# A change to a kernel

A Trainium2 kernel in raw Bass. Each change is traced through the code before it is run; then its result is given, and at the end why.

## The inputs

The reference program's inputs, by name, type and shape:

~~~text
x: float32 [32, 256, 128]
adj: float32 [32, 256, 256]
L0_gnn_epsilon: float32 []
L0_gnn_W1: float32 [128, 512]
L0_gnn_b1: float32 [512]
L0_gnn_rms_weight: float32 [512]
L0_gnn_W2: float32 [512, 128]
L0_gnn_b2: float32 [128]
L0_ffn_W_gat: float32 [128, 16]
L0_ffn_att_src: float32 [4, 4]
L0_ffn_att_dst: float32 [4, 4]
L0_ffn_b_gat: float32 [16]
L0_ffn_ln_gamma: float32 [16]
L0_ffn_ln_beta: float32 [16]
L0_ffn_W1: float32 [4, 128, 256]
L0_ffn_b1: float32 [4, 256]
L0_ffn_W2: float32 [4, 256, 128]
L0_ffn_b2: float32 [4, 128]
L0_ffn_edge_index: int32 [2, 524288]
~~~

## The kernel

This version passes the check below. Parts that the changes do not touch are left out, as marked.

~~~python
from contextlib import ExitStack
import concourse.bass as bass
from concourse import mybir
P = 128
GRAPHS, NODES, D = 32, 256, 128
H = 512
M = GRAPHS * NODES
TILES = M // P
EXPERTS, HEADS, F = 4, 4, 256
HK = HEADS * EXPERTS
EDGES = 524288
ECOLS = EDGES // P
ETILES = ECOLS + TILES
QUARTER = ECOLS // 4
# ... lines 15 to 31 stand in the diff
HC = H // P
FC = EXPERTS * F // P
GROUP, PAIR = 2 * P, 2
ARENA = 8 * OWNED * 2 + OWNED * ROW + 12 * OWNED
GROUPS = M // GROUP
KEPT = GROUPS // 4
EO = EXPERTS * D
BLOCK, SLOTS = 3, 4
BLOCKS = (GROUPS - KEPT) // BLOCK
VECTOR_BLOCKS = BLOCKS - 1
def build(nc, x, adj, eps, W1, b1, rms_w, W2, b2, W_gat, att_src, att_dst, b_gat, ln_g, ln_b,
          We1, be1, We2, be2, edges, out):
    fp32, i32, bf16 = mybir.dt.float32, mybir.dt.int32, mybir.dt.bfloat16
    ALU, ACT, AX = mybir.AluOpType, mybir.ActivationFunctionType, mybir.AxisListType
    ctx = ExitStack()
    with ctx:
        def sb(name, shape, dt=fp32):
            return ctx.enter_context(nc.sbuf_tensor("sb_" + name, shape, dt))
        def pb(name, shape, dt=fp32):
            return ctx.enter_context(nc.psum_tensor("ps_" + name, shape, dt))
        def sem(name):
            return ctx.enter_context(nc.semaphore(name))
        table = nc.dram_tensor("table", [M + 1, ROW], fp32, kind="Internal").ap()
        state = nc.dram_tensor("state", [M + 1, ROW], fp32, kind="Internal").ap()
        ident = sb("ident", [P, P])
        ones = sb("ones", [P, P])
# ... lines 58 to 71 left out
        we1 = sb("we1", [P, EXPERTS, F])
        be1_c = sb("be1_c", [P, FC])
        we2 = sb("we2", [P, FC, D])
        be2_r = sb("be2_r", [P, EO])
# ... lines 76 to 82 stand in the diff
                n = 1
                for k in shape:
                    n *= k
                words = n if dt in (fp32, i32) else (n + 1) // 2
                t = arena[:, take.at:take.at + words]
                take.at += words
                assert take.at <= ARENA, take.at
                t = t if dt == fp32 else t.bitcast(dt)
                letters = "abcd"[:len(shape)]
                if len(shape) > 1:
                    t = t.rearrange(f"p ({' '.join(letters)}) -> p {' '.join(letters)}",
                                    **{c: k for c, k in zip(letters[1:], shape[1:])})
                return t
            take.at = at
            return take
# ... lines 98 to 112 stand in the diff
        take = region(shared)
        xn = take([2, 2, D])
        adjT = take([2, 2, NODES])
        aggT = take([2, NODES])
# ... lines 117 to 119 left out
        assert take.at <= keys_at
        take = region(keys_at + ECOLS)
# ... lines 122 to 125 left out
        take = region(0)
        terms = take([8, OWNED])
        ow = take([2, HEADS, OWNED])
        own = take([OWNED])
        rows = take([OWNED, ROW])
        assert take.at == keys_at + ECOLS
        idxT = take([OWNED], i32)
        dloT = take([OWNED], bf16)
        take.at += OWNED // 2
        parts_at = take.at
        bi = take([OWNED], i32)
        bw = take([8, OWNED])
        def parts_in(at):
            return region(at)([CHUNKS, BATCH, 3, ROW], bf16)
        part_words = CHUNKS * BATCH * 3 * ROW // 2
# ... lines 141 to 147 stand in the diff
        srcs = take([ETILES], i32)
        dsts = take([ETILES], i32)
        take = region(0)
        hh = [take([FC, GROUP]) for _ in range(2)]
        eo = take([2, PAIR, EO])
        assert take.at <= 2 * 8 * OWNED
        eo_back = region(ARENA - SLOTS * BLOCK * PAIR * EO)([SLOTS, BLOCK * PAIR, EO])
        eo_kept = x2nT[:, :].rearrange("p (t c) -> p t c", c=EO)
        iota_lo = sb("iota_lo", [P, P, FB], bf16)
# ... lines 157 to 173 stand in the diff
        mv = sb("mv", [P, 2, 2, 2])
        var = sb("var", [P, 6])
        root = sb("root", [P, 6])
# ... lines 177 to 180 left out
        idx = sb("idx", [P, 2], i32)
# ... lines 182 to 191 left out
        sidx = sb("sidx", [P, 1], i32)
        late = sb("late", [P, 2 * TILES * (ROW + HK)])
        agg = late[:, 0:TILES * ROW].rearrange("p (t c) -> p t c", c=ROW)
        odd = late[0:OWN, TILES * ROW:2 * TILES * ROW].rearrange("p (t c) -> p t c", c=ROW)
        gf = late[:, 2 * TILES * ROW:TILES * (2 * ROW + HK)].rearrange("p (t c) -> p t c", c=HK)
        gw = late[:, TILES * (2 * ROW + HK):].rearrange("p (t c) -> p t c", c=HK)
# ... lines 198 to 203 stand in the diff
                  for k in range(2)]
        hot = [late[:, 2 * TILES * ROW:2 * TILES * ROW + CHUNKS * OWN * BATCH // 2].bitcast(bf16)
               .rearrange("p (c n b) -> p c n b", c=CHUNKS, b=BATCH), hot_over_terms]
        iota_batch = w1[:, 0:OWN * BATCH // 2].bitcast(bf16).rearrange("p (n b) -> p n b", b=BATCH)
# ... lines 208 to 219 left out
        bank_S = ps_four[:, 3, :]
# ... lines 221 to 224 left out
        ps_B = bank_O[:, 2 * D:2 * D + 2 * ROW]
        ps_F = bank_O[:, 0:TILES]
        ps_R, ps_X = bank_S[:, 0:NODES], bank_S[:, NODES:2 * NODES]
# ... lines 228 to 240 stand in the diff
                 "eq_ready", "as_in_psum", "mnew_ready", "ee_ready", "vals_ready", "sum_in_psum", "newrow_ready",
                 "setup_chain", "edge_chain", "gate_chain", "comb_chain", "ln1_stats", "ln1_mv", "ln2_stats",
                 "ln2_mv", "ms_ready", "newton", "root_ready", "rb_in_psum", "rb_ready", "gate_newton", "agg_in",
                 "gates_e", "gates_exp", "gates_ready", "hh_in_psum", "hh_ready", "eo_in_psum", "eo_used",
                 "combined", "others_combined", "sum_chain", "gated", "iota_done", "zero_done"]
# ... lines 246 to 253 stand in the diff
        out_stored = [sem(f"out_stored{p}") for p in range(2)]
        eo_stored = [sem(f"eo_stored{p}") for p in range(2)]
        quarter_loaded = [sem(f"quarter_loaded{k}") for k in range(4)]
        eo_loaded = [sem(f"eo_loaded{k}") for k in range(SLOTS)]
# ... lines 258 to 262 left out
        tab_t = table[0:M, :].rearrange("(g u q) c -> g q u c", u=2, q=P)
        FIRST, LOOP_FROM, LOOP_TO, END = -2, 6, GRAPHS - 2, GRAPHS + 5
        def piped(eng, step):
            for i in range(FIRST, LOOP_FROM):
                step(i, i % 2)
            with eng.Fori(LOOP_FROM // 2, LOOP_TO // 2) as j:
# ... lines 269 to 272 left out
        def on(i, lag):
            return not isinstance(i, int) or 0 <= i - lag < GRAPHS
        def some(eng, semaphore, value, most=GRAPHS):
            if not isinstance(value, int):
# ... lines 277 to 279 left out
        def alone(eng):
            eng.wait_ge(s["pool_const"], 2)
        def half(i, p):
            return (i - p) // 2 if isinstance(i, int) else (i - p) >> 1
        def batch_rows(k):
            return rows.rearrange("p (c n) v -> p c n v", c=CHUNKS)[:, :, k * BATCH:(k + 1) * BATCH, :]
# ... lines 286 to 290 left out
        def _(sp):
# ... lines 292 to 311 left out
                (lnb_r[:, :], ln_b[None, :].to_broadcast([P, HK])),
            ):
                with nc.allow_non_contiguous_dma(reason="small constants"):
# ... lines 315 to 323 stand in the diff
                    some(sp, x_loaded[p], 16 * half(i + 2, p), None)
                    sp.dma_start(xs[:, bass.ds(2 * (i + 2), 2), :], x_t[bass.ds(i + 2, 1), :, :, :][0]).then_inc(x_loaded[p], 16)
                if on(i, -1):
                    some(sp, s["adjT_in_psum"], i)
                    sp.dma_start(adjs[:, q, :, :], adj_t[bass.ds(i + 1, 1), :, :, :][0]).then_inc(adj_loaded[q], 16)
                if on(i, 5):
# ... lines 330 to 338 stand in the diff
                sp.dma_start(a_dst[:, :, :], table[0:M, HEADS:2 * HEADS].rearrange("(t q) c -> q t c", q=P)).then_inc(s["last_loaded"], 16)
            sp.dma_start(last_node[:, :], table[M - 1:M, :].to_broadcast([P, ROW])).then_inc(s["last_loaded"], 16)
            def ostore(g, p):
                sp.wait_ge(s["eo_used"], PAIR * g + PAIR)
                sp.dma_start(out_g[bass.ds(g, 1), :, :][0], eo[:, p, :, :].rearrange("p k c -> p (k c)")).then_inc(eo_stored[p], 16)
            with sp.Fori(0, (GROUPS - KEPT) // 2) as j:
# ... lines 345 to 347 left out
            sp.dma_start(agg[OWN:P, :, :], odd[:, :, :]).then_inc(s["odd_moved"], 16)
            sp.wait_ge(s["redo_ready"], 1)
            again = sp.value_load(redo[0:1, 0:1], min_val=0, max_val=1)
            with sp.If(again > 0):
                sp.wait_ge(s["sorted_over"], 1)
                sp.dma_start(srcs[:, 0:ECOLS], edges[0, :].rearrange("(p c) -> p c", p=P)).then_inc(s["edges_loaded"], 16)
                sp.dma_start(dsts[:, 0:ECOLS], edges[1, :].rearrange("(p c) -> p c", p=P)).then_inc(s["edges_loaded"], 16)
                sp.dma_start(table[M:M + 1, :], zrow[0:1, :]).then_inc(s["state_init"], 16)
                sp.dma_start(state[M:M + 1, :], st0[0:1, :]).then_inc(s["state_init"], 16)
# ... lines 357 to 360 left out
                sp.dma_start(agg[:, :, :], state[0:M, :].rearrange("(t q) c -> q t c", q=P)).then_inc(s["agg_in"], 16)
            def rstore(g, n, signal):
                sp.dma_start(out_t[bass.ds(g, n), :, :, :].rearrange("g q u d -> q g u d"),
                             xs[:, bass.ds(PAIR * g, PAIR * n), :].rearrange("q (g u) d -> q g u d", g=n)).then_inc(signal, 16)
# ... lines 365 to 378 left out
            for p in range(2):
                sp.wait_ge(eo_stored[p], 16 * (GROUPS - KEPT) // 2)
                sp.wait_ge(tb_stored[p], 16 * GRAPHS // 2)
        @block.gpsimd
        def _(pool):
            pool.memset(ident[:, :], 0.0).then_inc(s["const_a"], 1)
            pool.memset(ones[:, :], 1.0).then_inc(s["const_a"], 1)
            pool.wait_ge(s["const_a"], 2)
            pool.affine_select(out=ident[:, :], in_=ident[:, :], compare_op=ALU.not_equal, fill=1.0,
                               base=0, pattern=[[-1, P]], channel_multiplier=1).then_inc(s["pool_const"], 1)
            pool.affine_select(out=lower[:, :], in_=ones[:, :], compare_op=ALU.is_gt, fill=0.0,
                               base=0, pattern=[[-1, P]], channel_multiplier=1).then_inc(s["pool_const"], 1)
# ... lines 391 to 450 stand in the diff
                pool.wait_ge(s["sorted_over"], 1)
                pool.iota(srcs[:, ECOLS:ETILES], pattern=[[P, TILES]], base=0, channel_multiplier=1).then_inc(s["iota_done"], 1)
                pool.iota(dsts[:, ECOLS:ETILES], pattern=[[P, TILES]], base=0, channel_multiplier=1).then_inc(s["iota_done"], 1)
                pool.wait_ge(s["state_init"], 16 * (TILES + 2))
                last_row = pool.to_reg(M)
                def gather(rows, source, column, signal):
                    pool.indirect_dma_start(rows[:, :], None, source, bass.IndirectOffsetOnAxis(ap=idx[:, column:column + 1], axis=0),
                                            bounds_check=last_row, oob_is_err=False).then_inc(signal, 16)
                def edge_tile(t, p):
                    done, indices = pool.to_reg(t + 1), pool.to_reg(2 * t + 2)
                    alone(pool)
                    pool.wait_ge(s["idx_ready"], indices)
                    gather(srow, table, 0, src_in[p])
                    gather(drow, table, 1, dst_in[p])
                    gather(strow, state, 1, state_in[p])
                    alone(pool)
                    pool.wait_ge(s["newrow_ready"], done)
                    pool.indirect_dma_start(state, bass.IndirectOffsetOnAxis(ap=sidx[:, 0:1], axis=0), newrow[:, :], None,
                                            bounds_check=last_row, oob_is_err=False).then_inc(row_stored[p], 16)
                with pool.Fori(0, ETILES // 2) as j:
# ... lines 471 to 482 left out
        def _(pe):
            pe.wait_ge(s["pool_const"], 2)
            pe.wait_ge(s["weights"], 16 * 16)
            def step(i, p):
                q = 1 - p
                if on(i, 0):
                    pe.wait_ge(adj_loaded[p], 16 * half(i, p) + 16)
                    some(pe, s["adjT_ready"], i)
                    for nt in range(2):
                        for mt in range(2):
                            last = nc.tensor.transpose(ps_T[:, mt, nt * P:(nt + 1) * P],
                                                       adjs[:, p, nt, mt * P:(mt + 1) * P], ident[:, :])
                    last.then_inc(s["adjT_in_psum"], 1)
# ... lines 496 to 504 left out
                if on(i, 1):
                    pe.wait_ge(s["aggT_ready"], i)
# ... lines 507 to 509 left out
                    last.then_inc(s["h_in_psum"], 1)
                if on(i, 0):
                    pe.wait_ge(s["xn_ready"], i + 1)
                    pe.wait_ge(s["adjT_ready"], i + 1)
                    some(pe, s["aggT_ready"], i)
# ... lines 515 to 518 left out
                    last.then_inc(s["aggT_in_psum"], 1)
                if on(i, 3):
# ... lines 521 to 523 left out
                    for nt in range(2):
                        nc.tensor.matmul(ps_O[:, nt, :], ones[0:1, :], b2_r[:, :], start=True, stop=False)
# ... lines 526 to 529 left out
                if on(i, 2):
# ... lines 531 to 533 left out
                    for u in range(2):
                        last = nc.tensor.matmul(ps_R[:, u * P:(u + 1) * P], root[:, 2 + u:3 + u].to_broadcast([P, P]),
                                                ident[:, :], start=True, stop=True)
                    last.then_inc(s["rb_in_psum"], 1)
                if on(i, 4):
                    pe.wait_ge(s["x2n_ready"], i - 3)
                    some(pe, s["x2nT_ready"], i - 4)
                    for u in range(2):
                        last = nc.tensor.transpose(ps_X[:, u * P:(u + 1) * P], x2n[:, p, u, :], ident[:, :])
                    last.then_inc(s["x2nT_in_psum"], 1)
                if on(i, 1):
                    pe.wait_ge(s["sq_ready"], i)
                    some(pe, s["ms_ready"], i + 3, None)
                    some(pe, s["aggT_ready"], i + 1)
                    for u in range(2):
                        for c in range(HC):
# ... lines 550 to 555 stand in the diff
                for k in range(2):
                    last = nc.tensor.transpose(halfH[c][:, k * P:(k + 1) * P], bw[:, k, c * P:(c + 1) * P], ident[:, :])
                last.then_inc(s["idx_in_psum"], 1)
            obank = [bank_T[:, :], bank_A[:, :]]
            pe.wait_ge(s["idx_done"], CHUNKS)
            def experts(g, p, outs):
                def counts(b):
                    pe.wait_ge(s["hot_built"], 4 * g + b + 1)
                    for c in range(FB):
                        last = nc.tensor.matmul(ps_F, hot_lo[b % 2][:, :, c], hot_hi[b % 2][:, :, c],
                                                start=(isinstance(g, int) and g + b + c == 0),
                                                stop=(isinstance(g, int) and g == GROUPS - 1 and b == 3 and c == FB - 1))
                    last.then_inc(s["hot_used"], 1)
                more = not isinstance(g, int) or g < GROUPS
                for k in range(PAIR):
                    if more:
                        for e in (2 * k, 2 * k + 1):
                            some(pe, s["hh_ready"], 4 * g + e - 3, None)
                            for c in range(2):
                                last = nc.tensor.matmul(halfH[e][:, c * GROUP:(c + 1) * GROUP], we1[:, e, c * P:(c + 1) * P],
                                                        x2nT[:, bass.ds(g * GROUP, GROUP)], start=True, stop=True)
# ... lines 577 to 591 left out
            with pe.Fori(2, GROUPS // 2 - 1) as j:
# ... lines 593 to 595 left out
            experts(GROUPS - 1, 1, True)
            experts(GROUPS, 0, True)
            pe.wait_ge(s["eo_used"], TILES)
            pe.wait_ge(s["far_added"], 1)
# ... lines 600 to 606 stand in the diff
                    last = nc.tensor.transpose(banks[n % 8][:, c * P:(c + 1) * P], rows[:, c * P:(c + 1) * P, n], ident[:, :])
                last.then_inc(s["terms_in_psum"], 1)
            for k in range(2 * HEADS):
                pe.wait_ge(s["back_ready"], 1)
# ... lines 611 to 613 left out
                for c in range(CHUNKS):
                    last = nc.tensor.transpose(banks[k][:, c * P:(c + 1) * P], wt[:, c * P:(c + 1) * P], ident[:, :])
                last.then_inc(s["back_in_psum"], 1)
            for k in range(P // BATCH):
# ... lines 618 to 621 left out
                for b in range(BATCH):
                    at = b % 4 * 3 * ROW
                    for c in range(CHUNKS):
                        last = nc.tensor.matmul(sums[k % 2][0:OWN, b // 4, at:at + 3 * ROW], hot[k % 2][:, c, :, b],
# ... lines 626 to 629 left out
            with pe.If(again > 0):
                def edge_tile(t, p, j):
                    pe.wait_ge(s["dstf_ready"], t + 1)
                    pe.wait_ge(src_in[p], 16 * j + 16)
                    nc.tensor.matmul(bank_T[:, 0:P], dstf[:, 0:1].to_broadcast([P, P]), ident[:, :], start=True, stop=True)
                    for h in range(HEADS):
                        last = nc.tensor.matmul(halfH[0][:, h * P:(h + 1) * P], srow[:, h:h + 1].to_broadcast([P, P]),
                                                ident[:, :], start=True, stop=True)
                    last.then_inc(s["as_in_psum"], 1)
                    pe.wait_ge(s["vals_ready"], t + 1)
                    nc.tensor.matmul(bank_S[:, 0:ACC], eq[:, :], vals[:, :], start=True, stop=True).then_inc(s["sum_in_psum"], 1)
                with pe.Fori(0, ETILES // 2) as j:
# ... lines 642 to 644 left out
        def _(act):
            for c in range(4):
                act.wait_ge(s["valid_ready"], c + 1)
# ... lines 648 to 653 stand in the diff
                q = 1 - p
                if on(i, 1):
                    act.wait_ge(s["h_in_psum"], i)
                    some(act, s["ss_in_psum"], i - 2)
                    for c in range(HC):
                        last = nc.scalar.activation(sq[:, q, c, :], ps_H[:, q, c, :], ACT.Square, bias=b1_c[:, c:c + 1])
                    last.then_inc(s["sq_ready"], 1)
                if on(i, 0):
                    act.wait_ge(s["aggT_in_psum"], i + 1)
                    some(act, s["h_in_psum"], i - 1)
                    nc.scalar.activation(aggT[:, p, :], ps_A, ACT.Identity).then_inc(s["aggT_ready"], 1)
                if on(i, 2):
# ... lines 666 to 668 left out
                    nc.scalar.activation(rb[:, :], ps_R, ACT.Identity).then_inc(s["rb_ready"], 1)
                if on(i, 4):
                    act.wait_ge(s["x2nT_in_psum"], i - 3)
                    some(act, s["tb_in_psum"], i - 5)
                    nc.scalar.activation(x2nTc[:, p, :], ps_X, ACT.Identity)
                    nc.scalar.activation(x2nT[:, bass.ds((i - 4) * NODES, NODES)], ps_X,
                                         ACT.Identity).then_inc(s["x2nT_ready"], 1)
                if on(i, 2):
                    act.wait_ge(s["u_ready"], i - 1)
                    some(act, s["o_in_psum"], i - 3)
                    for c in range(HC):
                        last = nc.scalar.activation(ss[:, p, c, :], uu[:, p, c, :], ACT.Silu, scale=rms_c[:, c:c + 1])
                    last.then_inc(s["s_ready"], 1)
            piped(act, step)
            def experts(g, p):
                some(act, s["eo_in_psum"], 2 * g - 2, None)
                for e in range(EXPERTS):
                    act.wait_ge(s["hh_in_psum"], 4 * g + e + 1)
                    for c in range(2):
                        last = nc.scalar.activation(hh[p][:, 2 * e + c, :], halfH[e][:, c * GROUP:(c + 1) * GROUP], ACT.Gelu,
                                                    bias=be1_c[:, 2 * e + c:2 * e + c + 1])
# ... lines 690 to 692 left out
            with act.Fori(1, GROUPS // 2) as j:
                experts(2 * j, 0)
                experts(2 * j + 1, 1)
            for n in range(8):
                act.wait_ge(s["terms_in_psum"], n + 1)
                nc.scalar.activation(terms[:, n, :], banks[n][:, 0:OWNED], ACT.Identity).then_inc(s["terms_ready"], 1)
            act.wait_ge(s["exp_in"], 1)
            nc.scalar.activation(terms[:, 0:HEADS, :], terms[:, 0:HEADS, :], ACT.Exp).then_inc(s["exp_done"], 1)
            for k in range(HEADS, 2 * HEADS):
                act.wait_ge(s["back_in_psum"], k + 1)
                nc.scalar.activation(rows[:, :, k], banks[k][:, 0:OWNED], ACT.Identity).then_inc(s["weights_back"], 1)
            for k in range(HEADS):
                nc.scalar.activation(rows[:, :, k], banks[k][:, 0:OWNED], ACT.Identity).then_inc(s["maxima_back"], 1)
            act.wait_ge(s["maxima_back"], HEADS)
            act.wait_ge(s["vals_made"], 1)
            def hi(k):
                if k >= 3:
                    act.wait_ge(s["agg_in_psum"], k - 2)
                nc.scalar.activation(parts[k % 3][:, :, :, 0, :], batch_rows(k), ACT.Identity).then_inc(s["hi_ready"], 1)
            hi(0)
            hi(1)
            for k in range(P // BATCH):
                act.wait_ge(s["rem_ready"], k + 1)
                nc.scalar.activation(parts[k % 3][:, :, :, 1, :], batch_rows(k), ACT.Identity).then_inc(s["mid_ready"], 1)
                if k + 2 < P // BATCH:
                    hi(k + 2)
            act.wait_ge(s["merge_in"], 1)
            nc.scalar.activation(agg[:, :, 0:HEADS], agg[:, :, 0:HEADS], ACT.Exp)
            nc.scalar.activation(far_e[:, :, :], far_e[:, :, :], ACT.Exp).then_inc(s["merge_exp"], 1)
            act.wait_ge(s["redo_ready"], 1)
# ... lines 723 to 741 left out
        def _(dve):
            V = nc.vector
            prep_n = [0]
            def plink(ins):
                prep_n[0] += 1
                ins.then_inc(s["prep"], 1)
                dve.wait_ge(s["prep"], prep_n[0])
            w = [work[:, k, :] for k in range(3)]
            for c in range(4):
                dve.wait_ge(quarter_loaded[c], 32)
                at = slice(c * QUARTER, (c + 1) * QUARTER)
                kc = keys.rearrange("p g n -> p (g n)")[:, at].bitcast(i32)
                sc_, dc, vc = src[:, at], dst[:, at], valid[:, c, :]
                V.tensor_scalar(vc, dc, float(M), None, ALU.is_lt).then_inc(s["valid_ready"], 1)
                dve.wait_ge(s["valid_ready"], c + 1)
                plink(V.scalar_tensor_tensor(w[1], sc_, float(M - 1), vc, ALU.is_lt, ALU.mult))
                V.tensor_tensor(w[0], sc_, w[1], ALU.mult)
                plink(V.tensor_tensor(w[2], vc, w[1], ALU.subtract))
                plink(V.scalar_tensor_tensor(w[2], dc, float(K_FAR), w[2], ALU.add, ALU.mult))
                V.scalar_tensor_tensor(dc, dc, float(K_REAL), w[1], ALU.add, ALU.mult)
                plink(V.tensor_tensor(w[2].bitcast(i32), w[2], w[0], ALU.add))
                plink(V.scalar_tensor_tensor(kc, dc, 13, w[2].bitcast(i32), ALU.logical_shift_left, ALU.bitwise_or))
            sorts = [0]
            def top(sources, outs, passes):
                for n in range(passes):
                    marks = []
                    for x_, o in zip(sources, outs):
                        V.max(o[:, 8 * n:8 * n + 8], x_).then_inc(s["sorted_"], 1)
                        sorts[0] += 1
                        marks.append(sorts[0])
                    for x_, o, mark in zip(sources, outs, marks):
                        dve.wait_ge(s["sorted_"], mark)
                        V.match_replace(x_, o[:, 8 * n:8 * n + 8], x_, 0.0).then_inc(s["sorted_"], 1)
                        sorts[0] += 1
                    dve.wait_ge(s["sorted_"], sorts[0])
            def take_keys(first, past):
                for g in range(0, ECOLS // SEG, 4):
                    top([keys[:, g + u, :] for u in range(4)], [lev1[:, g + u, first:past] for u in range(4)], (past - first) // 8)
            take_keys(0, REAL1)
            first_real = 2.0 ** -125
            assert K_REAL << 13 == 1 << 24
            plink(V.scalar_tensor_tensor(real1, lev1[:, :, 0:REAL1], first_real, lev1[:, :, 0:REAL1], ALU.is_ge, ALU.mult))
# ... lines 784 to 806 stand in the diff
                ins.then_inc(s["setup_chain"], 1)
                dve.wait_ge(s["setup_chain"], setup[0])
            dve.wait_ge(s["weights"], 16 * 16)
            dve.wait_ge(s["pool_const"], 2)
            link1(V.memset(epsI[:, :], 0.0))
            for k in (0, 3):
                link1(V.tensor_scalar(epsI[:, k * P:(k + 1) * P], ident[:, :], eps_c[:, 0:1], None, ALU.mult))
# ... lines 814 to 821 left out
            def mean_var(k, n, src, stats, mvs):
# ... lines 823 to 825 left out
                alone(dve)
# ... lines 827 to 830 left out
            def rsqrt(name, v, y, w, scratch, count, fillers=()):
# ... lines 832 to 838 left out
                chain(V.tensor_scalar(y.bitcast(i32), v.bitcast(i32), 1, None, ALU.logical_shift_right))
                V.tensor_scalar(w, v, -0.5, None, ALU.mult)
                chain(V.tensor_scalar(y.bitcast(i32), y.bitcast(i32), -1.0, float(0x5F3759DF), ALU.mult, ALU.add))
# ... lines 842 to 847 left out
                assert n[0] == NEWTON_LINKS and not fillers
# ... lines 849 to 852 left out
            def step(i, p):
                q = 1 - p
                peeled = isinstance(i, int)
                if on(i, 0):
                    dve.wait_ge(s["adjT_in_psum"], i + 1)
                    if peeled:
                        some(dve, s["aggT_in_psum"], i - 1)
                    V.tensor_tensor(adjT[:, p, :, :].rearrange("p a b -> p (a b)"), bank_T[:, :], epsI[:, :], ALU.add).then_inc(s["adjT_ready"], 1)
# ... lines 861 to 876 left out
                        V.tensor_copy(tb[:, q, :, :], ps_B.rearrange("p (u c) -> p u c", u=2)).then_inc(s["tb_ready"], 1)
# ... lines 878 to 907 left out
                if on(i, -1):
                    if peeled:
                        some(dve, s["aggT_in_psum"], i)
                    for u in range(2):
                        last = V.tensor_scalar(xn[:, q, u, :], tiles(i + 1)[u], mv[:, q, u, 0:1], root[:, u:u + 1], ALU.subtract, ALU.mult)
                    last.then_inc(s["xn_ready"], 1)
                if on(i, 3):
                    xg = xs[:, bass.ds(2 * (i - 3), 2), :]
# ... lines 916 to 924 left out
                if on(i, 3):
                    alone(dve)
                    dve.wait_ge(s["x1_ready"], i - 2)
                    mean_var("ln2", i - 2, tiles(i - 3), st2, mv2[:, q, :, :])
            piped(dve, step)
            def slink(ins):
                own_n[0] += 1
# ... lines 932 to 938 stand in the diff
            top([blev1[:, GROUP_B2 * u:GROUP_B2 * (u + 1), :].rearrange("p a b -> p (a b)") for u in range(4)],
                [blev2[:, u * KEEP_B2:(u + 1) * KEEP_B2] for u in range(4)], KEEP_B2 // 8)
            slink(V.tensor_copy(blev2[:, 4 * KEEP_B2:4 * KEEP_B2 + OWN], self_keys[:, :].bitcast(fp32)))
            index, dlo, self_, nself, empty, lastw, nlast, tmp = (bw[:, k, :] for k in range(8))
            for c in range(CHUNKS):
                at = slice(c * P, (c + 1) * P)
                top([blev2], [own[:, at]], P // 8)
                ki = own[:, at].bitcast(i32)
                V.tensor_scalar(bi[:, at], ki, 13, None, ALU.logical_shift_right)
                slink(V.tensor_scalar(index[:, at].bitcast(i32), ki, M - 1, None, ALU.bitwise_and))
                V.tensor_scalar(tmp[:, at], bi[:, at], -float(K_REAL + M - 1), None, ALU.add)
                slink(V.tensor_scalar(self_[:, at], index[:, at].bitcast(i32), float(M - 1), None, ALU.is_equal))
                V.tensor_scalar(bi[:, at], bi[:, at], OWN - 1, None, ALU.bitwise_and)
                slink(V.tensor_tensor(tmp[:, at], tmp[:, at], self_[:, at], ALU.mult))
                V.tensor_copy(dlo[:, at], bi[:, at])
                V.tensor_tensor(index[:, at], index[:, at].bitcast(i32), tmp[:, at], ALU.add).then_inc(s["own_ready"], 1)
                dve.wait_ge(s["idx_in_psum"], c + 1)
                V.tensor_copy(dloT[:, at], halfH[c][:, P:2 * P])
                V.tensor_copy(idxT[:, at], halfH[c][:, 0:P]).then_inc(s["idx_done"], 1)
            slink(V.tensor_scalar(empty, own, 0.0, None, ALU.is_equal))
            V.reduce_sum(count[:, 0:1], empty, AX.X)
            slink(V.tensor_scalar(nself, self_, -1.0, 1.0, ALU.mult, ALU.add))
            V.memset(lastw[:, OWNED - 1:OWNED], 1.0)
            slink(V.tensor_copy(lastw[:, 0:OWNED - 1], self_[:, 1:OWNED]))
            slink(V.tensor_scalar(nlast, lastw, -1.0, 1.0, ALU.mult, ALU.add))
            take_keys(REAL1, KEEP1)
            k1 = lev1.rearrange("p a b -> p (a b)").bitcast(i32)
            V.tensor_scalar(far_i, k1, P - 1, None, ALU.bitwise_and).then_inc(s["far_taken"], 1)
            dve.wait_ge(s["far_taken"], 1)
            plink(V.tensor_copy(far_lo[:, :], far_i))
            plink(V.tensor_scalar(far_i, k1, 7, None, ALU.logical_shift_right))
            plink(V.tensor_scalar(far_hi[:, :], far_i, -float(K_FAR >> 7), None, ALU.add))
            obank = [bank_T[:, :], bank_A[:, :]]
            def hot_block(b, k):
                if not isinstance(b, int) or b < FARCOLS // FB:
                    some(dve, s["hot_used"], b - 1, None)
                    V.tensor_tensor(hot_lo[k], far_lo[:, bass.ds(b * FB, FB)].unsqueeze(1).to_broadcast([P, P, FB]),
                                    iota_lo[:, :, :], ALU.is_equal)
                    V.tensor_tensor(hot_hi[k], far_hi[:, bass.ds(b * FB, FB)].unsqueeze(1).to_broadcast([P, OWN, FB]),
                                    iota_lo[:, 0:OWN, :], ALU.is_equal).then_inc(s["hot_built"], 1)
            def hots(g):
                for k in range(PAIR):
                    hot_block(4 * g + 2 * k + 2, 0)
                    if not isinstance(g, int) or g > 0:
# ... lines 983 to 1010 left out
            dve.wait_ge(s["hot_used"], 4 * GROUPS)
            V.tensor_copy(far[:, :], ps_F).then_inc(s["far_added"], 1)
            dve.wait_ge(s["far_added"], 1)
            dve.wait_ge(s["valid_counted"], 4)
# ... lines 1015 to 1018 left out
            V.tensor_scalar(count[:, 3:4], count[:, 3:4], float(OWN - OWNED), None, ALU.add).then_inc(s["diff_ready"], 1)
            dve.wait_ge(s["total_in_psum"], 1)
            V.tensor_scalar(redo[:, :], bank_S[:, 0:1], 0.5, None, ALU.is_gt).then_inc(s["redo_ready"], 1)
# ... lines 1022 to 1095 left out
            dve.wait_ge(s["odd_moved"], 16)
# ... lines 1097 to 1100 left out
            V.tensor_tensor(far_e[:, :, :], far_e[:, :, :], a_dst[:, :, :], ALU.subtract).then_inc(s["merge_in"], 1)
            dve.wait_ge(s["merge_exp"], 1)
# ... lines 1103 to 1112 left out
            dve.wait_ge(s["redo_ready"], 1)
            again = dve.value_load(redo[0:1, 0:1], min_val=0, max_val=1)
            with dve.If(again > 0):
                V.memset(signal[:, :], 0.0).then_inc(s["sorted_over"], 1)
                dve.wait_ge(s["edges_loaded"], 32)
                V.tensor_scalar(srcs[:, 0:ECOLS], srcs[:, 0:ECOLS], M - 1, None, ALU.min).then_inc(s["edges_ready"], 1)
                V.tensor_scalar(dsts[:, 0:ECOLS], dsts[:, 0:ECOLS], M, None, ALU.min).then_inc(s["edges_ready"], 1)
# ... lines 1120 to 1122 left out
                def edge_tile(t, p, j):
# ... lines 1124 to 1129 left out
                    V.tensor_copy(idx[:, 0:1], srcs[:, bass.ds(t, 1)]).then_inc(s["idx_ready"], 1)
                    V.tensor_copy(idx[:, 1:2], dsts[:, bass.ds(t, 1)]).then_inc(s["idx_ready"], 1)
                    V.tensor_copy(dstf[:, :], dsts[:, bass.ds(t, 1)]).then_inc(s["dstf_ready"], 1)
                    dve.wait_ge(s["dstf_ready"], t + 1)
                    dve.wait_ge(s["as_in_psum"], t + 1)
                    V.tensor_scalar(eq[:, :], bank_T[:, 0:P], dstf[:, 0:1], None, ALU.is_equal).then_inc(s["eq_ready"], 1)
# ... lines 1136 to 1140 left out
                    for signal in (src_in, dst_in, state_in):
                        dve.wait_ge(signal[p], 16 * j + 16)
# ... lines 1143 to 1219 left out
            for b in range(VECTOR_BLOCKS):
                first = b * BLOCK * PAIR
# ... lines 1222 to 1252 left out
~~~

## The check

Each version is built for the chip and then run in the instruction-level simulator with its race detector on. The run must end, and the outputs must be finite and agree with the reference within bounds. A version can fail by a data race, a semaphore race, a deadlock, NaN or inf, wrong values, a read of memory that it has not written, or a refusal by the build. The simulator fills memory that was never written with NaN and refuses most reads of bytes that still belong to an earlier tile.

## Change 1, to the kernel above

~~~diff
--- before.py
+++ after.py
@@ -15,17 +15,14 @@
 ROW = 2 * HEADS + HK
 OWN = M // P
 SEG, KEEP1, REAL1, GROUP2, KEEP2, SENT = 128, 56, 24, 4, 56, 320
-CELL = 16
-BKEYS = P * CELL
+LIST, WINDOW = 480, 16
+BKEYS = P * WINDOW
 SEG_B, KEEP_B1, GROUP_B2, KEEP_B2, OWNED = 128, 40, 4, 104, 384
 CHUNKS = OWNED // P
 BATCH = 16
 K_REAL, K_FAR = 2048, 1 << 23
-SEND = 10
-PART = 80
 FARCOLS = (ECOLS // SEG) * KEEP1
 FB = 14
-GATHER = 16
 ACC = HEADS + HK
 LN_EPS, RMS_EPS = 1e-5, 1e-6
 LOW = -1e30
@@ -76,7 +73,7 @@
         xs = sb("xs", [P, TILES, D])
         x2nT = sb("x2nT", [P, M])
         outputs = nc.dram_tensor("outputs", [(GROUPS - KEPT) * P, PAIR * EO], fp32, kind="Internal").ap()
-        bkeys = nc.dram_tensor("bkeys", [P * BKEYS, 1], i32, kind="Internal").ap()
+        lists = nc.dram_tensor("lists", [P * LIST, 1], i32, kind="Internal").ap()
         arena = sb("arena", [P, ARENA])
         def region(at):
             def take(shape, dt=fp32):
@@ -98,15 +95,16 @@
         src = x2nT[:, 0:ECOLS].bitcast(i32)
         dst = x2nT[:, ECOLS:2 * ECOLS].bitcast(i32)
         take = region(0)
-        sent = take([SENT])
-        where = take([SENT], i32)
+        sent = take([LIST])
+        owner_i = take([448], i32)
+        owner = take([448])
+        sign_out = take([448])
         adjs = take([2, 2, NODES])
         shared = take.at
         work = take([3, QUARTER])
         valid = take([4, QUARTER])
         real1 = take([ECOLS // SEG, REAL1])
         lev2 = take([ECOLS // SEG // GROUP2, KEEP2])
-        rank_w = take([5, SENT])
         keys_at = 8 * OWNED * 2 + OWNED + OWNED * ROW - ECOLS
         assert take.at <= keys_at
         keys = region(keys_at)([ECOLS // SEG, SEG])
@@ -141,7 +139,6 @@
         parts = [parts_in(parts_at), parts_in(parts_at + part_words), parts_in(8 * OWNED)]
         hot_over_terms = region(0)([CHUNKS, OWN, BATCH], bf16)
         take = region(0)
-        bk = take([BKEYS])
         blev1 = take([BKEYS // SEG_B, KEEP_B1])
         blev2 = take([BKEYS // SEG_B // GROUP_B2 * KEEP_B2 + OWN])
         take = region(0)
@@ -157,17 +154,16 @@
         far_lo = sb("far_lo", [P, FARCOLS], bf16)
         far_hi = sb("far_hi", [P, FARCOLS], bf16)
         iota_own = sb("iota_own", [P, OWN])
-        bzeros = sb("bzeros", [P, 256], i32)
         self_keys = sb("self_keys", [P, OWN], i32)
-        place0 = sb("place0", [P, 1])
+        owner_mid = sb("owner_mid", [P, P])
+        owner_low = sb("owner_low", [P, 1], i32)
+        list_base = sb("list_base", [1, P])
+        above = sb("above", [P, P])
+        window_at = sb("window_at", [P, P], i32)
         far = sb("far", [P, TILES])
         valid_n = sb("valid_n", [P, 4])
         count = sb("count", [P, 4])
         last_node = sb("last_node", [P, ROW])
-        stage_k = sb("stage_k", [P, 2, SEND], i32)
-        stage_w = sb("stage_w", [P, 2, SEND], i32)
-        stage_i = sb("stage_i", [P, 2, GATHER], i32)
-        stage_r = sb("stage_r", [P, 2, GATHER, ROW])
         redo = sb("redo", [P, 1], i32)
         signal = sb("signal", [P, 1])
         st = sb("st", [P, 2, 6])
@@ -198,6 +194,7 @@
         lev1 = late[:, 0:FARCOLS].rearrange("p (g n) -> p g n", n=KEEP1)
         counted = late[:, 2 * FARCOLS:2 * FARCOLS + QUARTER]
         far_i = late[:, FARCOLS:2 * FARCOLS].bitcast(i32)
+        bk = late[:, FARCOLS:FARCOLS + BKEYS]
         half_block = P * FB // 2
         hot_lo = [late[:, k * half_block:(k + 1) * half_block].bitcast(bf16).rearrange("p (n c) -> p n c", c=FB) for k in range(2)]
         hot_hi = [late[:, (4 + k) * half_block // 2:(5 + k) * half_block // 2].bitcast(bf16).rearrange("p (n c) -> p n c", c=FB)
@@ -228,13 +225,13 @@
         halfH = [ps_H[:, k, 2 * j:2 * j + 2, :].rearrange("p a b -> p (a b)") for k in range(2) for j in range(2)]
         sums = [ps_H[:, :, :, :].rearrange("p a b n -> p (a b n)").rearrange("p (g w) -> p g w", g=4), ps_four[:, :, :]]
         banks = [bank_T[:, :], bank_A[:, :]] + halfH + [bank_O[:, :], bank_S[:, :]]
-        names = ["valid_ready", "valid_counted", "prep", "sorted_", "sent_ready", "bzero", "iotas", "hot_built",
-                 "hot_used", "far_added", "merge_in", "merge_exp", "bk_loaded", "own_prep", "own_ready",
+        names = ["valid_ready", "valid_counted", "prep", "sorted_", "sent_ready", "owners_ready", "above_counted", "above_in_psum", "windows_ready", "list_pad", "iotas", "hot_built",
+                 "hot_used", "far_added", "merge_in", "merge_exp", "lists_stored", "windows_in", "rows_in", "own_prep", "own_ready",
                  "idx_in_psum", "idx_done", "far_taken", "last_loaded", "terms_in_psum", "terms_ready",
                  "exp_in", "exp_done", "back_ready", "back_in_psum", "weights_back", "maxima_back", "vals_made",
                  "hots_built", "hi_ready", "rem_ready", "mid_ready", "lo_ready", "agg_in_psum", "agg_out",
-                 "odd_moved", "diff_ready", "total_in_psum", "redo_ready", "staged_k", "staged_i", "rows_moved",
-                 "bk_clear", "xn_ready", "adjT_in_psum", "adjT_ready", "aggT_in_psum", "aggT_ready", "h_in_psum",
+                 "odd_moved", "diff_ready", "total_in_psum", "redo_ready",
+                 "xn_ready", "adjT_in_psum", "adjT_ready", "aggT_in_psum", "aggT_ready", "h_in_psum",
                  "sq_ready", "ss_in_psum", "u_ready", "s_ready", "o_in_psum", "x1_ready", "x2n_ready",
                  "x2nT_in_psum", "x2nT_ready", "tb_in_psum", "tb_ready", "weights", "const_a", "wcat_ready",
                  "state_init", "pool_const", "edges_loaded", "edges_ready", "sorted_over", "idx_ready", "dstf_ready",
@@ -246,8 +243,6 @@
         s = {n: sem(n) for n in names}
         x_loaded = [sem(f"x_loaded{p}") for p in range(2)]
         adj_loaded = [sem(f"adj_loaded{p}") for p in range(2)]
-        scattered = [sem(f"scattered{p}") for p in range(2)]
-        gathered = [sem(f"gathered{p}") for p in range(2)]
         tb_stored = [sem(f"tb_stored{p}") for p in range(2)]
         src_in, dst_in, state_in, row_stored = ([sem(f"{n}{p}") for p in range(2)]
                                                 for n in ("src_in", "dst_in", "state_in", "row_stored"))
@@ -315,9 +310,6 @@
                     sp.dma_start(to, of).then_inc(s["weights"], 16)
                 n += 1
             assert n == 16
-            sp.wait_ge(s["bk_clear"], 1)
-            for k in range(8):
-                sp.dma_start(bkeys.rearrange("(p c) one -> p (c one)", p=P)[:, k * 256:(k + 1) * 256], bzeros[:, :]).then_inc(s["bzero"], 16)
             def step(i, p):
                 q = 1 - p
                 if on(i, -2):
@@ -330,9 +322,6 @@
                     sp.wait_ge(s["tb_ready"], i - 4)
                     sp.dma_start(tab_t[bass.ds(i - 5, 1), :, :, :][0], tb[:, q, :, :]).then_inc(tb_stored[q], 16)
             piped(sp, step)
-            for p in range(2):
-                sp.wait_ge(scattered[p], 16 * SENT // 2)
-            sp.dma_start(bk, bkeys.rearrange("(p c) one -> p (c one)", p=P).bitcast(fp32)).then_inc(s["bk_loaded"], 16)
             for p in range(2):
                 sp.wait_ge(tb_stored[p], 16 * GRAPHS // 2)
             with nc.allow_non_contiguous_dma(reason="four columns of the table"):
@@ -391,60 +380,31 @@
             pool.memset(zrow[:, :], 0.0).then_inc(s["zero_done"], 1)
             pool.memset(st0[:, 0:HEADS], LOW).then_inc(s["zero_done"], 1)
             pool.memset(st0[:, HEADS:ROW], 0.0).then_inc(s["zero_done"], 1)
-            pool.memset(bzeros[:, :], 0).then_inc(s["bk_clear"], 1)
             pool.iota(iota_lo[:, :, :], pattern=[[1, P], [0, FB]], base=0, channel_multiplier=0, allow_small_or_imprecise_dtypes=True).then_inc(s["iotas"], 1)
             pool.iota(iota_own[:, :], pattern=[[1, OWN]], base=0, channel_multiplier=0, allow_small_or_imprecise_dtypes=True).then_inc(s["iotas"], 1)
-            pool.iota(place0[:, :], pattern=[[0, 1]], base=0, channel_multiplier=CELL, allow_small_or_imprecise_dtypes=True).then_inc(s["iotas"], 1)
+            pool.iota(owner_mid[:, :], pattern=[[-2, P]], base=-2 * (K_REAL // OWN) - 1, channel_multiplier=0, allow_small_or_imprecise_dtypes=True).then_inc(s["iotas"], 1)
+            pool.iota(owner_low[:, :], pattern=[[0, 1]], base=K_REAL << 13, channel_multiplier=OWN << 13).then_inc(s["iotas"], 1)
+            pool.iota(list_base[:, :], pattern=[[2 * LIST, P]], base=448, channel_multiplier=0, allow_small_or_imprecise_dtypes=True).then_inc(s["iotas"], 1)
             pool.iota(self_keys[:, :], pattern=[[1 << 13, OWN]], base=(K_REAL << 13) + M - 1, channel_multiplier=OWN << 13).then_inc(s["iotas"], 1)
-            last_place = pool.to_reg(P * BKEYS - 1)
-            pool.wait_ge(s["bzero"], 8 * 16)
-            def send(j, p, n):
-                pool.wait_ge(s["sent_ready"], (n >> 2) + 1)
-                if not isinstance(n, int):
-                    pool.wait_ge(scattered[p], 16 * SEND * n)
-                pool.tensor_copy(stage_k[:, p, :], sent.bitcast(i32)[:, bass.ds(j * SEND, SEND)]).then_inc(s["staged_k"], 1)
-                pool.tensor_copy(stage_w[:, p, :], where[:, bass.ds(j * SEND, SEND)]).then_inc(s["staged_k"], 1)
-                both = pool.to_reg(2 * j + 2)
-                alone(pool)
-                pool.wait_ge(s["staged_k"], both)
-                for c in range(SEND):
-                    pool.indirect_dma_start(bkeys, bass.IndirectOffsetOnAxis(ap=stage_w[:, p, c:c + 1], axis=0), stage_k[:, p, c:c + 1], None,
-                                            bounds_check=last_place, oob_is_err=False).then_inc(scattered[p], 16)
-            send(0, 0, 0)
-            send(1, 1, 0)
-            with pool.Fori(1, SENT // SEND // 2) as j:
-                send(2 * j, 0, j)
-                send(2 * j + 1, 1, j)
+            last_window = pool.to_reg(P * LIST - WINDOW)
+            alone(pool)
+            pool.wait_ge(s["lists_stored"], 16)
+            pool.wait_ge(s["windows_ready"], 1)
+            for p in range(P):
+                pool.indirect_dma_start(bk.bitcast(i32)[:, p * WINDOW:(p + 1) * WINDOW], None, lists,
+                                        bass.IndirectOffsetOnAxis(ap=window_at[:, p:p + 1], axis=0),
+                                        bounds_check=last_window, oob_is_err=False).then_inc(s["windows_in"], 16)
             last_source = pool.to_reg(M - 1)
             for p in range(2):
                 pool.wait_ge(tb_stored[p], 16 * GRAPHS // 2)
-            def fetch(j, p, n):
-                pool.wait_ge(s["idx_done"], (n >> 2) + 1)
-                pool.tensor_copy(stage_i[:, p, :], idxT[:, bass.ds(j * GATHER, GATHER)]).then_inc(s["staged_i"], 1)
-                one = pool.to_reg(j + 1)
-                alone(pool)
-                pool.wait_ge(s["staged_i"], one)
-                for c in range(GATHER):
-                    pool.indirect_dma_start(stage_r[:, p, c, :], None, table[0:M, :], bass.IndirectOffsetOnAxis(ap=stage_i[:, p, c:c + 1], axis=0),
-                                            bounds_check=last_source, oob_is_err=False).then_inc(gathered[p], 16)
-            def move(j, p, n):
-                pool.wait_ge(gathered[p], 16 * GATHER * (n + 1))
-                pool.tensor_copy(rows[:, bass.ds(j * GATHER, GATHER), :], stage_r[:, p, :, :]).then_inc(s["rows_moved"], 1)
-                pool.wait_ge(s["rows_moved"], j + 1)
-            fetch(0, 0, 0)
-            fetch(1, 1, 0)
-            BEFORE_KEYS = (OWNED * ROW - ECOLS) // (ROW * GATHER) // 2
-            assert (2 * BEFORE_KEYS - 2) * GATHER * ROW <= OWNED * ROW - ECOLS
-            for first, past in ((1, BEFORE_KEYS), (BEFORE_KEYS, OWNED // GATHER // 2)):
-                if first > 1:
+            free_rows = (OWNED * ROW - ECOLS) // ROW
+            for j in range(OWNED):
+                if j % P == 0:
+                    pool.wait_ge(s["idx_done"], j // P + 1)
+                if j == free_rows:
                     pool.wait_ge(s["far_taken"], 1)
-                with pool.Fori(first, past) as j:
-                    move(2 * j - 2, 0, j - 1)
-                    fetch(2 * j, 0, j)
-                    move(2 * j - 1, 1, j - 1)
-                    fetch(2 * j + 1, 1, j)
-            move(OWNED // GATHER - 2, 0, OWNED // GATHER // 2 - 1)
-            move(OWNED // GATHER - 1, 1, OWNED // GATHER // 2 - 1)
+                pool.indirect_dma_start(rows[:, j, :], None, table[0:M, :], bass.IndirectOffsetOnAxis(ap=idxT[:, j:j + 1], axis=0),
+                                        bounds_check=last_source, oob_is_err=False).then_inc(s["rows_in"], 16)
             pool.wait_ge(s["redo_ready"], 1)
             again = pool.value_load(redo[0:1, 0:1], min_val=0, max_val=1)
             with pool.If(again > 0):
@@ -550,6 +510,10 @@
                             last = nc.tensor.matmul(ps_Q[:, u:u + 1], sq[:, q, c, u * P:(u + 1) * P], ones[:, 0:1],
                                                     start=(c == 0), stop=(c == HC - 1))
                     last.then_inc(s["ss_in_psum"], 1)
+            pe.wait_ge(s["above_counted"], P)
+            pe.wait_ge(s["iotas"], 6)
+            nc.tensor.matmul(bank_S[:, 0:P], above[:, :], ident[:, :], start=True, stop=False)
+            nc.tensor.matmul(bank_S[:, 0:P], ones[0:1, :], list_base[:, :], start=False, stop=True).then_inc(s["above_in_psum"], 1)
             piped(pe, step)
             for c in range(CHUNKS):
                 pe.wait_ge(s["own_ready"], c + 1)
@@ -600,7 +564,7 @@
             pe.wait_ge(s["diff_ready"], 1)
             nc.tensor.matmul(bank_S[:, 0:1], ones[:, :], count[:, 3:4], start=True, stop=True).then_inc(s["total_in_psum"], 1)
             pe.wait_ge(s["redo_ready"], 1)
-            pe.wait_ge(s["rows_moved"], OWNED // GATHER)
+            pe.wait_ge(s["rows_in"], 16 * OWNED)
             pe.wait_ge(s["idx_done"], CHUNKS)
             for n in range(2 * HEADS):
                 for c in range(CHUNKS):
@@ -648,6 +612,18 @@
                 if c:
                     act.wait_ge(s["valid_counted"], c)
                 nc.scalar.activation(counted, valid[:, c, :], ACT.Identity, accum_out=valid_n[:, c:c + 1]).then_inc(s["valid_counted"], 1)
+            act.wait_ge(s["owners_ready"], 1)
+            act.wait_ge(s["iotas"], 6)
+            for o in range(P):
+                if o:
+                    act.wait_ge(s["above_counted"], o)
+                nc.scalar.activation(sign_out, owner, ACT.Sign, bias=owner_mid[:, o:o + 1], scale=2.0,
+                                     accum_out=above[:, o:o + 1]).then_inc(s["above_counted"], 1)
+            act.wait_ge(s["sent_ready"], 1)
+            act.wait_ge(s["list_pad"], 1)
+            act.dma_start(lists.rearrange("(p c) one -> p (c one)", p=P), sent.bitcast(i32)).then_inc(s["lists_stored"], 16)
+            act.wait_ge(s["above_in_psum"], 1)
+            nc.scalar.activation(window_at[:, :], bank_S[:, 0:P], ACT.Identity, scale=0.5).then_inc(s["windows_ready"], 1)
             act.wait_ge(s["weights"], 16 * 16)
             act.wait_ge(s["pool_const"], 2)
             def step(i, p):
@@ -784,23 +760,13 @@
             for g in range(0, 8, 4):
                 top([real1[:, GROUP2 * (g + u):GROUP2 * (g + u + 1), :].rearrange("p a b -> p (a b)") for u in range(4)],
                     [lev2[:, g + u, :] for u in range(4)], KEEP2 // 8)
-            owner, same, rank, place, bad = (rank_w[:, k, :] for k in range(5))
-            V.memset(same[:, 0:1], 0.0)
-            dve.wait_ge(s["iotas"], 4)
-            for k in range(SENT // PART):
-                first, past = k * PART, (k + 1) * PART
-                at, new = slice(first, past), slice(max(first, 1), past)
-                top([lev2.rearrange("p a b -> p (a b)")], [sent[:, at]], PART // 8)
-                plink(V.tensor_scalar(where[:, at], sent[:, at].bitcast(i32), 19, None, ALU.logical_shift_right))
-                plink(V.tensor_scalar(owner[:, at], where[:, at], -float(K_REAL // OWN), None, ALU.add))
-                V.tensor_scalar(bad[:, at], owner[:, at], 0.0, float(1 << 22), ALU.is_lt, ALU.mult)
-                plink(V.tensor_tensor(same[:, new], owner[:, new], owner[:, new.start - 1:past - 1], ALU.is_equal))
-                plink(V.tensor_tensor_scan(rank[:, 0:past], same[:, 0:past], same[:, 0:past], 0.0, ALU.mult, ALU.add))
-                plink(V.tensor_scalar(place[:, at], rank[:, at], CELL - 0.5, float(1 << 22), ALU.is_gt, ALU.mult))
-                V.tensor_tensor(bad[:, at], bad[:, at], rank[:, at], ALU.add)
-                plink(V.scalar_tensor_tensor(place[:, at], owner[:, at], float(BKEYS), place[:, at], ALU.mult, ALU.add))
-                plink(V.tensor_tensor(place[:, at], place[:, at], bad[:, at], ALU.add))
-                V.tensor_scalar(where[:, at], place[:, at], place0[:, 0:1], None, ALU.add).then_inc(s["sent_ready"], 1)
+            found = lev2.rearrange("p a b -> p (a b)")
+            plink(V.tensor_scalar(owner_i, found.bitcast(i32), 19, None, ALU.logical_shift_right))
+            V.tensor_copy(owner, owner_i).then_inc(s["owners_ready"], 1)
+            V.memset(sent[:, SENT:LIST], 0.0).then_inc(s["list_pad"], 1)
+            top([found], [sent], SENT // 8)
+            dve.wait_ge(s["sorted_"], sorts[0])
+            V.tensor_copy(signal[:, :], sent[:, 0:1]).then_inc(s["sent_ready"], 1)
             setup = [0]
             def link1(ins):
                 setup[0] += 1
@@ -932,7 +898,11 @@
                 ins.then_inc(s["own_prep"], 1)
                 dve.wait_ge(s["own_prep"], own_n[0])
             own_n = [0]
-            dve.wait_ge(s["bk_loaded"], 16)
+            dve.wait_ge(s["windows_in"], 16 * P)
+            for p in range(2):
+                dve.wait_ge(tb_stored[p], 16 * GRAPHS // 2)
+            dve.wait_ge(s["iotas"], 6)
+            slink(V.scalar_tensor_tensor(bk, bk, owner_low[:, 0:1].bitcast(fp32), bk, ALU.is_ge, ALU.mult))
             segs = bk.rearrange("p (g n) -> p g n", n=SEG_B)
             for g in range(0, BKEYS // SEG_B, 4):
                 top([segs[:, g + u, :] for u in range(4)], [blev1[:, g + u, :] for u in range(4)], KEEP_B1 // 8)
~~~

### Trace

1. Hunks in order.
 - Constants: LIST=480, WINDOW=16; CELL, SEND, PART and GATHER go; BKEYS stays 2048.
 - DRAM `lists` replaces `bkeys`.
 - Arena: sent, owner_i, owner and sign_out come ahead of adjs; rank_w goes; blev1/blev2 move to word 0; `bk` moves into `late`.
 - SBUF: stages and bzeros go; owner_mid, owner_low, list_base, above and window_at arrive.
 - Semaphore names change.
 - SP loses the zeroing and the bk load.
 - Pool: scatter becomes 128 window gathers, and staged row fetches become 384 direct gathers.
 - PE: two matmuls into bank_S before `piped`, and a new rows wait.
 - ACT: 128 Sign activations, one DMA, one window activation.
 - DVE: the rank code becomes owner extraction and one sort, followed later by a filter on bk.

2. Arena space. sent 480 + 3*448 = 1824, adjs 1024, so shared = 2848. work 3072, valid 4096, real1 768, lev2 448 end at 11232. keys_at = 6144+384+9216-4096 = 11648, so the first assert holds. The second assert covers xn 512, adjT 1024, aggT 512 and unseen lines 117 to 119. Room after those three is 11648-2848-2048 = 6752. The left-out tiles cannot be summed; three buffers of [2, HC, NODES] = 2048 words each would fit (6144). SBUF tensors outside the arena shrink: about 1097 words go and 513 arrive.

3. Window arithmetic. Key >> 19 is (dst+2048)>>6, that is 32+owner. owner_mid[o] = -65-2o, so 2*owner_i+mid = 2(owner-o)-1, odd and never zero. Over 448 entries the sum is 2*cnt-448, where cnt counts owners above o. Zero entries give owner_i=0 and count as below. The matmul with `above` as stationary gives out[o,p]=above[p,o]. `list_base` adds 960p+448, and scale 0.5 leaves 480p+cnt. For p=0, cnt=0 that is 0; for p=64, cnt=100 it is 30820; the largest is 60960+448=61408, below `last_window` = 61424. The largest window ends at 464 within its list of 480. All these integers are exact in fp32.

4. Does a window hold wrong owners? The list is descending, so the window starts at owner o's first key and what follows is smaller. `owner_low` is (1<<24)+(o<<19), the smallest key of owner o, and the filter `ALU.is_ge, ALU.mult` zeroes smaller ones. Bit patterns from 1<<24 up are normal floats and order as integers do. Sixteen slots per sender equals the old CELL, and 320 sent is unchanged, so the overflow cases are the same two as before.

5. Is `found` destroyed before the owners are read? `plink(... owner_i, found ...)` waits for completion before `top([found], [sent], ...)`, whose match_replace alters lev2. `owner` copies from owner_i after that wait, with owners_ready on the copy. ACT waits owners_ready and iotas 6. Pool posts exactly six iotas: lo, own, mid, low, base, self_keys.

6. Is `sent` complete when stored? Forty passes write columns 0 to 319, the memset writes 320 to 479. sent_ready comes from a copy after all sort counts; list_pad covers the memset. The ACT queue is an HWDGE issuer, so the plain copy is legal there. Pool waits the full 16 on lists_stored; the Trainium skill's DMA page says only the full 16 means all data landed.

7. bank_S. The first matmul has `start=True` and the second accumulates over the same columns, both starting at row 0. ACT reads after above_in_psum. Could PE write ps_R there too early? The first ps_R write is at i=2, after step i=1 waited `aggT_ready` 1, which ACT posts behind the window activation in its FIFO. The kernel puts one increment on the last of several activations, as in `last.then_inc(s["sq_ready"], 1)`, and this relies on the same order. Nothing on PE touches ps_X before i=4.

8. `bk` in late: columns 1792 to 3839. lev1 is 0 to 1791, disjoint. far_i 1792 to 3583 overlaps, but DVE writes it after bk's sort waits. counted is 3584 to 4607 and overlaps 256 columns of bk. ACT writes counted in the first four activations, and the gathers wait windows_ready from a later ACT activation, so counted is finished. Every bk word is written: 128 times 16 = 2048. DVE waits `windows_in` 2048, the complete total, so shared increments are harmless.

9. blev1 at 0 to 639 and blev2 at 640 to 1119 overwrite sent, owner_i and the start of owner. windows_in follows lists_stored and windows_ready, so the DMA read of sent and all Sign reads of owner are over. Removing bk_loaded also removed its wait for the end of the pipeline; the added `tb_stored` waits of 16*GRAPHS//2 replace that before own at 6144 is written over pipeline buffers.

10. Row gathers. free_rows = 5120//24 = 213. Row 212 ends at 6528+213*24 = 11640, below keys at 11648. Row 213 spans 11640 to 11664, and `if j == free_rows` waits far_taken, which follows take_keys(REAL1, KEEP1). idxT is awaited at j=0, 128, 256 by idx_done 1, 2, 3. j=383 ends at 15744, where idxT starts. PE now waits `rows_in` 16*384, the full total. The printed lines show no remaining wait on rows_moved, bk_loaded or the scattered pair.

11. Deadlock. ACT blocks on DVE's sort, then on PE's above_in_psum; PE needs only above_counted, iotas, weights. DVE's sort needs nothing from ACT. Pool needs lists_stored and windows_ready, then tb_stored. DVE waits windows_in after its own pipeline, which Pool gates only by pool_const and iotas, both posted before Pool's waits on lists_stored and windows_ready. No cycle.

12. Operand legality. Sign is named among the shipped functions by the Trainium skill's ScalarE page, and bias is a [P,1] pointer. The window activation writes int32 to SBUF from fp32 PSUM; the skill does not forbid the dtype there. The window gather has a 16-word destination against `lists` rows of one element; the index scales by one element, and the destination sets the run. The Trainium skill does not say how a gather longer than the source row is treated, so this point stays open.

13. Weighing. No race, cycle or missing writer was found, and the arithmetic is exact. The riskiest new access is the 16-word window gather into bk, ordered by `pool.wait_ge(s["lists_stored"], 16)` and `pool.wait_ge(s["windows_ready"], 1)`. Its longer-than-row form and the unseen arena lines are the remaining doubts, both tending to a build refusal or wrong data. The forecast is a pass.

Verdict before the run: it passes the check (chance of passing: 76 in 100).

### Result

The version passed the check. It also gave the right result on a Trainium2 chip.

## Why change 1 passed

A near version failed with a data race:

~~~text
RaceCondition: Single-core race (core 0)
WRITE(sb_arena) without proper synchronization with prior op READ(sb_arena) that updates tb_stored0 to 256, but this WRITE only waited on tb_stored0 >= 240. The prior op is SDMA packets on HWDGE queue of SP (qSPDynamicHW) engines 0,1,2,3,4,5,6,7,8,9,10,11,12,13,14,15 (#118 on engine 0).
Prior Instruction I-194 :  SP DMACopy wait:S[tb_ready]>=31 out=[dt.float32@table_set+184320:[[24, 128], [3072, 2], [1, 24]]] in=[dt.float32@sb_arena_set+18816:[[19968, 128], [24, 2], [1, 24]]] queue=qSPDynamicHW mode=Copy oob_is_err=True cce_op=AluOpType.bypass single_packet=False ant_dge_precooked=True  update:S[tb_stored0]+=16
[cut]
~~~

From that version to this one:

~~~diff
--- before.py
+++ after.py
@@ -900,4 +900,6 @@
             own_n = [0]
             dve.wait_ge(s["windows_in"], 16 * P)
+            for p in range(2):
+                dve.wait_ge(tb_stored[p], 16 * GRAPHS // 2)
             dve.wait_ge(s["iotas"], 6)
             slink(V.scalar_tensor_tensor(bk, bk, owner_low[:, 0:1].bitcast(fp32), bk, ALU.is_ge, ALU.mult))
~~~

The easiest break is the overwrite of the table-store buffers. The near version lacks only the two DVE waits on `tb_stored`. Its message names an SP copy that waits `tb_ready` 31, reads `sb_arena` from offset 18816, row length 19968 (ARENA in words), and raises `tb_stored0` to 256. The conflicting write had waited for 240 only: the last store on that parity was uncovered.

Recounting the takes, `bw` starts at word 16896, and 18816 is its sixth row, `lastw`. The message does not name the writer; likely it is the DVE copy into `lastw`. `windows_in` counts gathers of `lists` and says nothing of the table stores. `dve.wait_ge(tb_stored[p], 16 * GRAPHS // 2)` asks for 256 on both parities, before all of DVE's later arena writes.

The earlier kernel had no such printed wait on DVE. There `bk_loaded` came from a load behind the stores on SP's queue. The DMA page says a semaphore write lands after every earlier write from that SDMA engine. Both DMAs span 128 partitions, 16 engines, so this likely protected the stores' reads. Removing that load removed the order. The rule that a DVE overwrite of an SP store's source must await that store's full count, or the full count of a later DMA on the same queue and engines, follows from message and DMA page.

The trace in hindsight. Step 9 decided it: it saw that `bk_loaded` carried the end of the pipeline and that the `tb_stored` waits replace it. It named `own` as the protected write; the near run's address lies in `bw`. Which pipeline buffers lie under `own` rests on left-out lines.

False, step 11: "PE needs only above_counted, iotas, weights". PE also waits `pe.wait_ge(s["pool_const"], 2)`; Pool posts both before its own waits on the new chain, so no cycle follows.

Step 2 rested on left-out takes; step 12 left the 16-word gather from one-element rows open. The result settles the first, since the build fits; that gather was accepted, and the outputs were right in the simulator and on the chip.

To carry over. When a change removes a DMA whose completion a later overwrite waited for, check which earlier stores on that queue it also covered, and that each one's own semaphore, or that of a later DMA on the same queue and engines, is awaited to its full count before their source bytes are rewritten.
